# A change to a kernel

A Trainium2 kernel in raw Bass. Each change is traced through the code before it is run; then its result is given, and at the end why.

## The inputs

From the reference program:

~~~python
kernel_name = 'mk_gnn_resnorm_d1_gnn_r8_c1f8e8'
_drawn_inputs = setup_inputs
def setup_inputs(seed: int=0):
    np.random.seed(seed)
    _w = jnp.asarray
    def _rec_inputs():
        import jax
        import jax.numpy as jnp
        _gk = jax.random.key(seed)
        x = -0.0005121 + 1.001 * jax.random.normal(jax.random.fold_in(_gk, 1), (12500, 64), jnp.float32)
        src = jax.random.randint(jax.random.fold_in(_gk, 2), (200000,), 0, 12500, jnp.int32)
        dst = jax.random.randint(jax.random.fold_in(_gk, 3), (200000,), 0, 12500, jnp.int32)
        _o = jnp.argsort(dst, stable=True)
        src = src[_o]
        dst = dst[_o]
        edge_type_64 = jax.random.randint(jax.random.fold_in(_gk, 12), (200000,), 0, 64, jnp.int32)
        return (x, src, dst, edge_type_64)
    x, src, dst, edge_type_64 = _rec_inputs()
    def _L0_gnn_setup():
        import jax, jax.numpy as jnp
        import numpy as np
        N_NODES = 6250
        N_EDGES = 50000
        IN_DIM = 64
        OUT_DIM = 64
        NUM_RELS = 64
        NUM_BASES = 8
        key = jax.random.key(seed)
        k = jax.random.split(key, 8)
        node_feat = jax.random.normal(k[0], (N_NODES, IN_DIM), dtype=jnp.float32)
        src = jax.random.randint(k[1], (N_EDGES,), 0, N_NODES, dtype=jnp.int32)
        dst = jax.random.randint(k[2], (N_EDGES,), 0, N_NODES, dtype=jnp.int32)
        edge_type = jax.random.randint(k[3], (N_EDGES,), 0, NUM_RELS, dtype=jnp.int32)
        bound = 1.0 / np.sqrt(IN_DIM)
        weight = jax.random.uniform(k[4], (NUM_BASES, IN_DIM, OUT_DIM), dtype=jnp.float32, minval=-bound, maxval=bound)
        w_comp = jax.random.uniform(k[5], (NUM_RELS, NUM_BASES), dtype=jnp.float32, minval=-bound, maxval=bound)
        loop_weight = jax.random.uniform(k[6], (IN_DIM, OUT_DIM), dtype=jnp.float32, minval=-bound, maxval=bound)
        bias = jnp.zeros((OUT_DIM,), dtype=jnp.float32)
        return {'node_feat': node_feat, 'weight': weight, 'w_comp': w_comp, 'loop_weight': loop_weight, 'bias': bias, 'src': src, 'dst': dst, 'edge_type': edge_type}
    _L0_gnn_all = _L0_gnn_setup()
    _L0_gnn_in = {k: v for k, v in _L0_gnn_all.items() if k in ('weight', 'w_comp', 'loop_weight', 'bias')}
    del _L0_gnn_all
    return {'x': x, 'src': src, 'dst': dst, 'edge_type_64': edge_type_64, 'L0_gnn_weight': _L0_gnn_in['weight'], 'L0_gnn_w_comp': _L0_gnn_in['w_comp'], 'L0_gnn_loop_weight': _L0_gnn_in['loop_weight'], 'L0_gnn_bias': _L0_gnn_in['bias']}
def setup_inputs(seed=0):
    import zlib
    import numpy as np
    out = dict(_drawn_inputs(seed))
    spreads = {'L0_gnn_bias': (0.0, 0.1)}
    factors = {'L0_gnn_weight': 3.104, 'L0_gnn_w_comp': 3.139}
    for name, (base, spread) in spreads.items():
        noise = np.random.default_rng([zlib.crc32(name.encode()), seed]).standard_normal(out[name].shape)
        drawn = base * np.exp(spread * noise) if base else spread * noise
        out[name] = jnp.asarray(drawn.astype(out[name].dtype))
    for name, factor in factors.items():
        out[name] = (out[name] * factor).astype(out[name].dtype)
    return out
~~~

## The kernel

This version passes the check below. Parts that the changes do not touch are left out, as marked.

~~~python
import concourse.bass as bass
from concourse import mybir
from contextlib import ExitStack
def rgcn_kernel(nc, x, src, dst, etype, weight, w_comp, loop_w, bias, out):
    fp32, bf16, i32 = mybir.dt.float32, mybir.dt.bfloat16, mybir.dt.int32
    ALU, ACT, AX = mybir.AluOpType, mybir.ActivationFunctionType, mybir.AxisListType
    ds = bass.ds
    N, D = x.shape
    E = src.shape[0]
    NB = weight.shape[0]
    NT = w_comp.shape[0]
    P = 128
    D1 = D + 1
    NH = NB // 2
    WIN = 13
    CQ = 4
    QR = 4
    CR = CQ * QR
    ER = P * CR
    NR = -(-E // ER)
    NC = -(-E // P)
    LAST = NR - 1
    EL = E - LAST * ER
    CL = NC - LAST * CR
    NBLK = -(-N // P)
    NPAD = NBLK * P
    HW = NH * WIN
    SW = NB * WIN
    RW = CR * WIN
    FAR = 4096.0
    EPS = 1e-5
    LATE = 2
    assert NR == NBLK and RW <= 512 and CQ * SW <= 512 and NPAD >= N + WIN
    assert 2 * NT == P and 2 * D == P and NH * P <= 512
    def chunks_of(i, q):
        if isinstance(i, int) and i == LAST:
            return max(0, min(CQ, CL - CQ * q))
        return CQ
    def ahead(i, q, by):
        return i + (q + by) // QR, (q + by) % QR
    def exists(i, q):
        return not isinstance(i, int) or (0 <= i <= LAST and chunks_of(i, q) > 0)
    ctx = ExitStack()
    with ctx:
        def sb(name, shape, dt):
            return ctx.enter_context(nc.sbuf_tensor(name, shape, dt))
        def pb(name, shape, dt=fp32):
            return ctx.enter_context(nc.psum_tensor(name, shape, dt))
        def sem(name):
            return ctx.enter_context(nc.semaphore(name))
        def sems(name, n=QR):
            return [sem(f"{name}{j}") for j in range(n)]
        src_nat = sb("src_nat", [NR, ER], i32)
        dst_nat = sb("dst_nat", [NR, ER], i32)
        typ_nat = sb("typ_nat", [NR, ER], i32)
        src_f = sb("src_f", [NR, ER], fp32)
        rel_f = sb("rel_f", [NR, ER], fp32)
        typ_b = sb("typ_b", [NR, ER], bf16)
        src_t = sb("src_t", [P, NR * CR], fp32)
        rel_t = sb("rel_t", [P, NR * CR], fp32)
        lo = sb("lo", [NR, CR], fp32)
        hi = sb("hi", [NR, CR], fp32)
        span = sb("span", [NR, CR], fp32)
        wide = sb("wide", [NR, CR], fp32)
        shift = sb("shift", [NR, CR], fp32)
        lo_i = sb("lo_i", [NR, CR], i32)
        base_row = sb("base_row", [1, NR * CR], i32)
        round_lo = sb("round_lo", [NR, 1], fp32)
        finished_to = sb("finished_to", [P, 1], fp32)
        odd = sb("odd", [NR, 2], fp32)
        odd_i = sb("odd_i", [1, 1], i32)
        iota_p = sb("iota_p", [P, 1], fp32)
        type_p = sb("type_p", [P, 1], fp32)
        type_hi = sb("type_hi", [P, 1], fp32)
        iota_w = sb("iota_w", [P, WIN], fp32)
        ident = sb("ident", [P, P], fp32)
        ident_b = sb("ident_b", [P, P], bf16)
        ones = sb("ones", [P, 1], fp32)
        eps = sb("eps", [P, 1], fp32)
        wc = sb("wc", [P, NB], fp32)
        wc_rest = sb("wc_rest", [P, NB], fp32)
# ... lines 82 to 85 left out
        W = sb("W", [P, NH, D1], fp32)
        count_w = sb("count_w", [P, D1], bf16)
        loop_aug = sb("loop_aug", [D1, D1], fp32)
        acc_aug = sb("acc_aug", [D1, D1], fp32)
        idx = sb("idx", [P, QR, CQ], i32)
# ... lines 91 to 93 left out
        S = sb("S", [P, QR, CQ * SW], fp32)
        Z = sb("Z", [P, NH, RW], fp32)
        acc = sb("acc", [D1, NPAD], fp32)
        xb = sb("xb", [P, D], fp32)
        xbT = sb("xbT", [D1, P], fp32)
# ... lines 99 to 107 left out
        ob = sb("ob", [P, D], fp32)
        g_idx_sb = sb("g_idx_sb", [P, 1], i32)
        g_x = sb("g_x", [P, D], fp32)
        g_mask = sb("g_mask", [P, 1], fp32)
# ... lines 112 to 114 left out
        cf_ps = [pb(f"cf_ps{k}", [P, 512]) for k in range(2)]
        z_ps = [pb(f"z_ps{k}", [P, 512]) for k in range(2)]
        p_ps = pb("p_ps", [P, 512])
        f_ps = pb("f_ps", [P, 512])
        xbT_ps = f_ps[0:D, 0:P]
        fin_ps = f_ps[:, 256:256 + D1]
        def cf_slot(q):
            return cf_ps[q % 2][:, (q // 2) * 64:(q // 2) * 64 + CQ * NB].rearrange("p (c b) -> p c b", b=NB)
        src_in, dst_in, typ_in, w_in = sem("src_in"), sem("dst_in"), sem("typ_in"), sem("w_in")
        pads_set, wc_set, W_set = sem("pads_set"), sem("wc_set"), sem("W_set")
        base_in = sem("base_in")
        pool_const, dve_const = sem("pool_const"), sem("dve_const")
        src_cast, src_tr, src_out = sem("src_cast"), sem("src_tr"), sem("src_out")
        rel_set, rel_tr, rel_out = sem("rel_set"), sem("rel_tr"), sem("rel_out")
        typ_cast, lo_set, odd_set, odd_sum, odd_out = (
            sem("typ_cast"), sem("lo_set"), sem("odd_set"), sem("odd_sum"), sem("odd_out"))
        ident_cast, wc_split = sem("ident_cast"), sem("wc_split")
        step = sem("step")
        acc_zero, acc_zero_act, count_set = sem("acc_zero"), sem("acc_zero_act"), sem("count_set")
        idx_ready, gathered = sems("idx_ready"), sems("gathered")
        typ_spread, type_hot = sems("typ_spread"), sems("type_hot")
        cf_done, s_done, z_done, z_copied = sems("cf_done"), sems("s_done"), sems("z_done"), sems("z_copied")
        node_hot, projected, added = sem("node_hot"), sem("projected"), sem("added")
        x_in, stored = sem("x_in"), sem("stored")
        xbT_done, xbT_copied, accb_done, fin_done = sem("xbT_done"), sem("xbT_copied"), sem("accb_done"), sem("fin_done")
        deg1_done, norm_done, h_done, y_done = sem("deg1_done"), sem("norm_done"), sem("h_done"), sem("y_done")
        stats_done, mv_done, std_done, rstd_done, ob_done = (
            sem("stats_done"), sem("mv_done"), sem("std_done"), sem("rstd_done"), sem("ob_done"))
        waits_passed = sem("waits_passed")
        arrived = sem("arrived")
        g_idx, g_gathered, g_spread, g_hot, g_coef, g_masked, g_scaled, g_diag, g_z, g_zcopied, g_msg, g_added = (
            sem(f"g_{n}") for n in ("idx", "gathered", "spread", "hot", "coef", "masked", "scaled", "diag",
                                    "z", "zcopied", "msg", "added"))
        def load_rows(eng, nat, table, rows, done):
            if rows is None:
                eng.dma_start(nat[LAST:NR, 0:EL], table[LAST * ER:E].rearrange("(p e) -> p e", e=EL)).then_inc(done, 16)
            else:
                a, b = rows
                eng.dma_start(nat[a:b, :], table[a * ER:b * ER].rearrange("(p e) -> p e", e=ER)).then_inc(done, 16)
        PAD0 = LAST // 32 * 32
        def sync_load(sp, k, n):
            rows = N - k * P if isinstance(k, int) and k == NBLK - 1 else P
            sp.wait_ge(y_done, n)
            sp.wait_ge(xbT_done, n)
            sp.dma_start(xb[0:rows, :], x[ds(k * P, rows), :]).then_inc(x_in, 16)
        def sync_store(sp, k, n):
            rows = N - k * P if isinstance(k, int) and k == NBLK - 1 else P
            sp.wait_ge(ob_done, n + 1)
            sp.dma_start(out[ds(k * P, rows), :], ob[0:rows, :]).then_inc(stored, 16)
        def pe_xbT(pe, n):
            pe.wait_ge(x_in, n * 16 + 16)
            pe.wait_ge(xbT_copied, n)
            pe.wait_ge(h_done, n)
            carry_waits(pe)
            nc.tensor.transpose(xbT_ps, xb[:, :], ident[:, :]).then_inc(xbT_done, 1)
        def pe_fin(pe, n):
            pe.wait_ge(accb_done, n + 1)
            pe.wait_ge(xbT_copied, n + 1)
            pe.wait_ge(h_done, n)
            nc.tensor.matmul(fin_ps, accb[:, :], acc_aug[:, :], start=True, stop=False)
            nc.tensor.matmul(fin_ps, xbT[:, :], loop_aug[:, :], start=False, stop=True).then_inc(fin_done, 1)
        def act_xbT(act, n):
            act.wait_ge(xbT_done, n + 1)
            act.wait_ge(fin_done, n)
            nc.scalar.copy(xbT[0:D, :], xbT_ps).then_inc(xbT_copied, 1)
        def act_accb(act, k, n):
            act.wait_ge(fin_done, n)
            nc.scalar.copy(accb[:, :], acc[:, ds(k * P, P)]).then_inc(accb_done, 1)
        def act_relu(act, n):
            act.wait_ge(norm_done, n + 1)
            act.wait_ge(y_done, n)
            nc.scalar.activation(h[:, :], fin_ps[:, 0:D], ACT.Relu, scale=norm[:, :]).then_inc(h_done, 1)
        def act_std(act, n):
            act.wait_ge(mv_done, n + 1)
            act.wait_ge(rstd_done, n)
            nc.scalar.activation(std[:, :], mv[:, 1:2], ACT.Sqrt, bias=eps[:, :]).then_inc(std_done, 1)
        def dve_norm(dve, n):
            dve.wait_ge(fin_done, n + 1)
            dve.wait_ge(h_done, n)
            nc.vector.reciprocal(norm[:, :], fin_ps[:, D:D1]).then_inc(norm_done, 1)
        def dve_layernorm(dve, n):
            dve.wait_ge(h_done, n + 1)
            dve.wait_ge(x_in, n * 16 + 16)
            nc.vector.tensor_tensor(y[:, :], h[:, :], xb[:, :], ALU.add).then_inc(y_done, 1)
            dve.wait_ge(y_done, n + 1)
            nc.vector.bn_stats(stats[:, :], y[:, :]).then_inc(stats_done, 1)
            dve.wait_ge(stats_done, n + 1)
            carry_waits(dve)
            nc.vector.bn_aggr(mv[:, :], stats[:, :]).then_inc(mv_done, 1)
        def dve_out(dve, n):
            dve.wait_ge(std_done, n + 1)
            nc.vector.reciprocal(rstd[:, :], std[:, :]).then_inc(rstd_done, 1)
            dve.wait_ge(rstd_done, n + 1)
            dve.wait_ge(stored, n * 16)
            nc.vector.tensor_scalar(ob[:, :], y[:, :], mv[:, 0:1], rstd[:, :],
                                    ALU.subtract, ALU.mult).then_inc(ob_done, 1)
        def carry_waits(eng):
            eng.sem_inc(waits_passed, 1)
        def general_rounds():
            full = EL // P
            return [(0, LAST, 0, CR, P), (LAST, NR, 0, full, P), (LAST, NR, full, CL, EL - full * P)]
        def general(eng, nloads, body):
            for i0, i1, j0, j1, edges in general_rounds():
                with eng.Fori(i0, i1) as i:
                    with eng.Fori(j0, j1) as j:
                        body(i, j, edges)
        def rendezvous(eng, *made):
            for s in made:
                eng.sem_inc(s, 1)
            eng.drain().then_inc(arrived, 1)
            eng.wait_ge(arrived, 5)
        block = ctx.enter_context(nc.Block())
        @block.sync
        def _(sp):
            load_rows(sp, src_nat, src, (0, PAD0), src_in)
            load_rows(sp, dst_nat, dst, (0, PAD0), dst_in)
            load_rows(sp, typ_nat, etype, (0, PAD0), typ_in)
            for n, (nat, table, done) in enumerate(((src_nat, src, src_in), (dst_nat, dst, dst_in),
                                                    (typ_nat, etype, typ_in))):
                sp.wait_ge(pads_set, n + 1)
                load_rows(sp, nat, table, (PAD0, LAST), done)
                load_rows(sp, nat, table, None, done)
            sp.dma_start(wc[0:NT, 0:NB], w_comp).then_inc(wc_set, 16)
            sp.dma_start(wc[NT:P, 0:NB], w_comp).then_inc(wc_set, 16)
            sp.wait_ge(W_set, 3)
            sp.dma_start(W[0:D, :, 0:D], weight[0:NH].rearrange("b i o -> i b o")).then_inc(w_in, 16)
            sp.dma_start(W[D:P, :, 0:D], weight[NH:NB].rearrange("b i o -> i b o")).then_inc(w_in, 16)
            sp.dma_start(loop_aug[0:D, 0:D], loop_w).then_inc(w_in, 16)
            sp.dma_start(loop_aug[D:D1, 0:D], bias.rearrange("(a o) -> a o", a=1)).then_inc(w_in, 16)
            sp.wait_ge(ident_cast, 2)
            sp.dma_start(acc_aug[D:D1, 0:D], bias.rearrange("(a o) -> a o", a=1)).then_inc(w_in, 16)
            sp.wait_ge(lo_set, 1)
            sp.dma_start(base_row[0:1, :].rearrange("a (r c) -> a r c", c=CR), lo_i[:, :]).then_inc(base_in, 16)
            def finish_round(k):
                sync_load(sp, k, k)
                sync_store(sp, k, k)
            finish_round(0)
            with sp.Fori(1, NBLK - 1) as k:
                finish_round(k)
            finish_round(NBLK - 1)
            sp.wait_ge(stored, 16 * NBLK)
            sp.wait_ge(odd_out, 1)
            redo = sp.value_load(odd_i[0:1, 0:1], min_val=0, max_val=1)
            with sp.If(redo == 1):
                rendezvous(sp)
                with sp.Fori(0, NBLK - 1) as k:
                    sync_load(sp, k, k + NBLK)
                    sync_store(sp, k, k + NBLK)
                sync_load(sp, NBLK - 1, 2 * NBLK - 1)
                sync_store(sp, NBLK - 1, 2 * NBLK - 1)
                sp.wait_ge(stored, 32 * NBLK)
        @block.gpsimd
        def _(pool):
            pool.memset(ident[:, :], 0.0).then_inc(pool_const, 1)
            pool.iota(iota_p[:, :], [[0, 1]], base=0, channel_multiplier=1,
                      allow_small_or_imprecise_dtypes=True).then_inc(pool_const, 1)
            pool.iota(iota_w[:, :], [[1, WIN]], base=0, channel_multiplier=0,
                      allow_small_or_imprecise_dtypes=True).then_inc(pool_const, 1)
            pool.wait_ge(pool_const, 3)
            pool.affine_select(out=ident[:, :], in_=ident[:, :], compare_op=ALU.not_equal, fill=1.0,
                               base=0, pattern=[[-1, P]], channel_multiplier=1).then_inc(pool_const, 1)
            def gather_round(i):
                for q in range(QR):
                    n = chunks_of(i, q)
                    if not n:
                        continue
                    pool.wait_ge(idx_ready[q], i + 1)
                    pool.wait_ge(z_done[q], i)
                    carry_waits(pool)
                    for c in range(n):
                        pool.indirect_dma_start(
                            out=xg[:, q, c, 0:D], out_offset=None, in_=x[:, :],
                            in_offset=bass.IndirectOffsetOnAxis(ap=idx[:, q, c:c + 1], axis=0),
                            bounds_check=last_node, oob_is_err=False).then_inc(gathered[q], 16)
            last_node = pool.to_reg(N - 1)
            gather_round(0)
            with pool.Fori(1, LAST) as i:
                gather_round(i)
            gather_round(LAST)
            pool.wait_ge(odd_out, 1)
            redo = pool.value_load(odd_i[0:1, 0:1], min_val=0, max_val=1)
            with pool.If(redo == 1):
                rendezvous(pool)
                def body(i, j, edges):
                    c = i * CR + j
                    pool.wait_ge(g_idx, c + 2)
                    pool.wait_ge(g_z, c + 1)
                    carry_waits(pool)
                    pool.indirect_dma_start(
                        out=g_x[:, 0:D], out_offset=None, in_=x[:, :],
                        in_offset=bass.IndirectOffsetOnAxis(ap=g_idx_sb[:, :], axis=0),
                        bounds_check=last_node, oob_is_err=False).then_inc(g_gathered, 16)
                general(pool, 0, body)
        @block.scalar
        def _(act):
            act.wait_ge(src_in, 48)
            QE = CQ * P
            for q in range(QR):
                nc.scalar.copy(src_f[:, q * QE:(q + 1) * QE], src_nat[:, q * QE:(q + 1) * QE]).then_inc(src_cast, 1)
                if q == 0:
                    act.wait_ge(src_tr, 1)
                    tr = z_ps[0][:, 0:CQ * NR].rearrange("p (c r) -> p r c", c=CQ)
                    nc.scalar.copy(idx[:, 0, :], tr[:, 0, :]).then_inc(idx_ready[0], 1)
            src_v = src_t[:, :].rearrange("p (r c) -> p r c", c=CR)
            for q in range(QR):
                act.wait_ge(src_tr, q + 1)
                tr = z_ps[q % 2][:, 0:CQ * NR].rearrange("p (c r) -> p r c", c=CQ)
                if q:
                    nc.scalar.copy(idx[:, q, :], tr[:, 0, :]).then_inc(idx_ready[q], 1)
                nc.scalar.copy(src_v[:, :, q * CQ:(q + 1) * CQ], tr).then_inc(src_out, 1)
            act.wait_ge(typ_in, 48)
            nc.scalar.copy(typ_b[:, :], typ_nat[:, :]).then_inc(typ_cast, 1)
            act.wait_ge(acc_zero, 1)
            half = NPAD // 2
            nc.scalar.copy(acc[:, half:NPAD], acc[:, 0:half]).then_inc(acc_zero_act, 1)
            def edge_round(i, finish):
                for q in range(QR):
                    n = chunks_of(i, q)
                    if not n:
                        continue
                    if finish and q == 2:
                        act.wait_ge(added, i * CR)
                        act_accb(act, i - LATE, i - LATE)
                        act_xbT(act, i - LATE)
                    if not (isinstance(i, int) and i == LAST):
                        act.wait_ge(gathered[q], i * (16 * CQ) + 16 * CQ)
                        if isinstance(i, int) and i == 0:
                            act.wait_ge(src_out, QR)
                        nc.scalar.copy(idx[:, q, :], src_t[:, ds(i * CR + (CR + q * CQ), CQ)]).then_inc(idx_ready[q], 1)
                    act.wait_ge(z_done[q], i + 1)
                    nc.scalar.copy(
                        Z[:, :, q * CQ * WIN:(q * CQ + n) * WIN].rearrange("p b (c w) -> p b c w", w=WIN),
                        z_ps[q % 2][:, 0:n * HW].rearrange("p (c b w) -> p b c w", b=NH, w=WIN),
                    ).then_inc(z_copied[q], 1)
                if finish:
                    act_relu(act, i - LATE)
                    act_std(act, i - LATE)
# ... lines 352 to 364 left out
            with act.If(redo == 1):
                rendezvous(act, g_idx, g_zcopied)
                def body(i, j, edges):
                    c = i * CR + j
                    act.wait_ge(g_z, c + 1)
                    nc.scalar.copy(g_idx_sb[:, :], src_t[:, ds(c, 1)]).then_inc(g_idx, 1)
                    act.wait_ge(g_z, c + 2)
                    nc.scalar.copy(Z[:, :, :].rearrange("p b w -> p (b w)")[:, 0:NH * P],
                                   z_ps[0][:, 0:NH * P]).then_inc(g_zcopied, 1)
                general(act, 0, body)
                act.wait_ge(g_added, E + 1)
# ... lines 376 to 378 left out
                    act_relu(act, k + NBLK)
                    act_std(act, k + NBLK)
        @block.vector
        def _(dve):
            nsteps = [0]
            def then(ins):
                nsteps[0] += 1
                ins.then_inc(step, 1)
                dve.wait_ge(step, nsteps[0])
            nc.vector.memset(src_nat[PAD0:NR, EL:ER], 0).then_inc(pads_set, 1)
            nc.vector.memset(dst_nat[PAD0:NR, EL:ER], N - 1).then_inc(pads_set, 1)
            nc.vector.memset(typ_nat[PAD0:NR, EL:ER], NT).then_inc(pads_set, 1)
            nc.vector.memset(W[:, :, :], 0.0).then_inc(W_set, 1)
            nc.vector.memset(loop_aug[:, :], 0.0).then_inc(W_set, 1)
            nc.vector.memset(ones[:, :], 1.0)
            nc.vector.memset(eps[:, :], EPS)
            nc.vector.memset(count_w[:, 0:D], 0.0)
            nc.vector.memset(count_w[:, D:D1], 1.0).then_inc(count_set, 1)
            dve.wait_ge(W_set, 2)
            nc.vector.memset(loop_aug[D:D1, D:D1], 1.0).then_inc(W_set, 1)
            nc.vector.memset(xbT[D:D1, :], 1.0)
            nc.vector.memset(xb[:, :], 0.0)
            dve.wait_ge(dst_in, 48)
            dv = dst_nat[:, :].rearrange("r (c e) -> r c e", e=P)
            nc.vector.tensor_reduce(lo[:, :], dv, AX.X, ALU.min)
            then(nc.vector.tensor_reduce(hi[:, :], dv, AX.X, ALU.max))
            nc.vector.tensor_copy(lo_i[:, :], lo[:, :]).then_inc(lo_set, 1)
            then(nc.vector.tensor_tensor(span[:, :], hi[:, :], lo[:, :], ALU.subtract))
            then(nc.vector.tensor_scalar(wide[:, :], span[:, :], float(WIN), None, ALU.is_ge))
            then(nc.vector.scalar_tensor_tensor(out=shift[:, :], in0=wide[:, :], scalar=-FAR, in1=lo[:, :],
                                                op0=ALU.mult, op1=ALU.add))
            rv = rel_f[:, :].rearrange("r (c e) -> r c e", e=P)
            for q in range(QR):
                cs = slice(q * CQ, (q + 1) * CQ)
                nc.vector.tensor_tensor(rv[:, cs, :], dv[:, cs, :],
                                        shift[:, cs].unsqueeze(2).broadcast_to([NR, CQ, P]),
                                        ALU.subtract).then_inc(rel_set, 1)
            dve.wait_ge(pool_const, 4)
            nc.vector.tensor_copy(ident_b[:, :], ident[:, :]).then_inc(ident_cast, 1)
            nc.vector.tensor_copy(acc_aug[:, :], ident[0:D1, 0:D1]).then_inc(ident_cast, 1)
            then(nc.vector.tensor_scalar(type_hi[:, :], iota_p[:, :], float(NT), -float(NT), ALU.is_ge, ALU.mult))
            then(nc.vector.tensor_tensor(type_p[:, :], iota_p[:, :], type_hi[:, :], ALU.add))
            dve.wait_ge(wc_set, 32)
            then(nc.vector.tensor_copy(wc_hi[:, :], wc[:, :]))
            then(nc.vector.tensor_tensor(wc_rest[:, :], wc[:, :], wc_hi[:, :], ALU.subtract))
            nc.vector.tensor_copy(wc_a[0:NT, :], wc_hi[0:NT, :])
            then(nc.vector.tensor_copy(wc_a[NT:P, :], wc_rest[NT:P, :]))
            then(nc.vector.tensor_copy(wc_b[:, :], wc_rest[:, :]))
            then(nc.vector.tensor_tensor(wc_low[:, :], wc_rest[:, :], wc_b[:, :], ALU.subtract))
            then(nc.vector.memset(wc_b[:, :], 0.0))
            nc.vector.tensor_copy(wc_b[0:NT, :], wc_low[0:NT, :]).then_inc(wc_split, 1)
            rel_v = rel_t[:, :].rearrange("p (r c) -> p r c", c=CR)
            for q in range(QR):
                dve.wait_ge(rel_tr, q + 1)
                last = nc.vector.tensor_copy(
                    rel_v[:, :, q * CQ:(q + 1) * CQ],
                    (z_ps[0] if q % 2 else p_ps)[:, 0:CQ * NR].rearrange("p (c r) -> p r c", c=CQ)).then_inc(rel_out, 1)
            def nodes(i):
                n = sum(chunks_of(i, q) for q in range(QR))
                nc.vector.tensor_tensor(
                    node_1h[:, ds(i * RW, n * WIN)].rearrange("p (c w) -> p c w", w=WIN),
                    iota_w[:, :].unsqueeze(1).broadcast_to([P, n, WIN]),
                    rel_t[:, ds(i * CR, n)].unsqueeze(2).broadcast_to([P, n, WIN]),
                    ALU.is_equal).then_inc(node_hot, 1)
            def hot(i, q):
                if not exists(i, q):
                    return
                n = chunks_of(i, q)
                before, qb = ahead(i, q, -2)
                dve.wait_ge(typ_spread[q], i + 1)
                if exists(before, qb):
                    dve.wait_ge(cf_done[qb], before + 1)
                nc.vector.tensor_scalar(type_1h[:, q % 2, 0:n * P], typ_ps[q % 2][:, 0:n * P], type_p[:, :], None,
                                        ALU.is_equal).then_inc(type_hot[q], 1)
            def spread(i, q):
                if not exists(i, q):
                    return
                n = chunks_of(i, q)
                before, qb = ahead(i, q, -QR)
                dve.wait_ge(cf_done[q], i + 1)
                dve.wait_ge(node_hot, i + 1)
                if exists(before, qb):
                    dve.wait_ge(z_done[q], i)
                nc.vector.tensor_tensor(
                    S[:, q, 0:n * SW].rearrange("p (c b w) -> p c b w", b=NB, w=WIN),
                    node_1h[:, ds(i * RW + q * CQ * WIN, n * WIN)].rearrange("p (c w) -> p c w", w=WIN)
                    .unsqueeze(2).broadcast_to([P, n, NB, WIN]),
                    cf_slot(q)[:, 0:n, :].unsqueeze(3).broadcast_to([P, n, NB, WIN]),
                    ALU.mult).then_inc(s_done[q], 1)
            def edge_round(i, finish):
                for q in range(QR):
                    hot(*ahead(i, q, 3))
                    if q == 1 and not (isinstance(i, int) and i == LAST):
                        nodes(i + 1)
                    spread(*ahead(i, q, 2))
                    if q < 2 and not (isinstance(i, int) and i == 0):
                        add_chunks(i - 1, q * 2 * CQ, (q + 1) * 2 * CQ)
                    if finish and q == 2:
                        dve_norm(dve, i - LATE)
                if finish:
                    dve_layernorm(dve, i - LATE)
                    dve_out(dve, i - LATE)
            def add_chunks(r, first, end):
                dve.wait_ge(projected, r + 1)
                for g in range(first, end, CQ):
                    m = min(CQ, end - g)
                    _, bases = nc.values_load_multi_w_load_instructions(
                        base_row[0:1, ds(r * CR + g, m)], [mybir.EngineType.DVE], min_val=0, max_val=N - 1,
                        skip_runtime_bounds_check_because="a chunk's smallest destination is a node's number")
                    for c in range(m):
                        at = acc[:, ds(bases[c], WIN)]
                        dve.wait_ge(added, r * CR + (g + c))
                        nc.vector.tensor_tensor(at, p_ps[0:D1, (g + c) * WIN:(g + c + 1) * WIN], at,
                                                ALU.add).then_inc(added, 1)
            half = NPAD // 2
            nc.vector.memset(acc[:, 0:half], 0.0).then_inc(acc_zero, 1)
            dve.wait_ge(rel_out, QR)
            nodes(0)
            hot(0, 0)
            hot(0, 1)
            spread(0, 0)
            hot(0, 2)
            spread(0, 1)
            edge_round(0, False)
            dve.wait_ge(base_in, 16)
            then(nc.vector.tensor_reduce(round_lo[:, :], lo[:, :], AX.X, ALU.min))
            then(nc.vector.tensor_scalar(finished_to[:, :], iota_p[:, :], float(P), -float((LATE - 1) * P), ALU.mult, ALU.add))
            nc.vector.tensor_tensor(odd[:, 0:1], round_lo[:, :], finished_to[0:NR, :], ALU.is_lt)
            nc.vector.tensor_reduce(odd[:, 1:2], wide[:, :], AX.X, ALU.max).then_inc(odd_set, 1)
            dve.wait_ge(odd_sum, 1)
            nc.vector.tensor_scalar(odd_i[:, :], f_ps[0:1, 0:1], 0.0, None, ALU.is_gt).then_inc(odd_out, 1)
            dve.wait_ge(acc_zero_act, 1)
            for i in range(1, LATE + 1):
                edge_round(i, i >= LATE)
# ... lines 513 to 521 left out
            with dve.If(redo == 1):
                rendezvous(dve, g_hot, g_masked, g_scaled, g_diag, g_added)
                diag = S[:, :, :].rearrange("p q s -> p (q s)")[:, 0:NB * P].rearrange("p (b e) -> p b e", e=P)
                def body(i, j, edges):
# ... lines 526 to 534 left out
                    dve.wait_ge(g_scaled, c + 2)
                    nc.vector.tensor_scalar(g_count[:, :], ident[:, :], g_mask[:, :], None, ALU.mult)
                    nc.vector.tensor_tensor(diag, ident[:, :].unsqueeze(1).broadcast_to([P, NB, P]),
                                            g_cf[:, :].unsqueeze(2).broadcast_to([P, NB, P]),
                                            ALU.mult).then_inc(g_diag, 1)
                    dve.wait_ge(g_msg, c + 2)
                    carry_waits(dve)
                    with dve.Fori(0, edges) as e:
                        _, (node,) = nc.values_load_multi_w_load_instructions(
                            dst[ds(c * P + e, 1)].unsqueeze(0), [mybir.EngineType.DVE], min_val=0, max_val=N - 1,
                            skip_runtime_bounds_check_because="a destination is a node's number")
                        at = acc[:, ds(node, 1)]
                        dve.wait_ge(g_added, c * P + e + 1)
                        nc.vector.tensor_tensor(at, f_ps[0:D1, ds(e, 1)], at, ALU.add).then_inc(g_added, 1)
                general(dve, 0, body)
                with dve.Fori(0, NBLK) as k:
                    dve_norm(dve, k + NBLK)
                    dve_layernorm(dve, k + NBLK)
                    dve_out(dve, k + NBLK)
        @block.tensor
        def _(pe):
            pe.wait_ge(pool_const, 4)
            for q in range(QR):
                pe.wait_ge(src_cast, q + 1)
                if q >= 2:
                    pe.wait_ge(src_out, q - 1)
                for c in range(CQ):
                    j = q * CQ + c
                    last = nc.tensor.transpose(z_ps[q % 2][:, c * NR:(c + 1) * NR], src_f[:, j * P:(j + 1) * P],
                                               ident[0:NR, 0:NR])
                last.then_inc(src_tr, 1)
            for q in range(QR):
                pe.wait_ge(rel_set, q + 1)
                if q == 1:
                    pe.wait_ge(src_out, QR)
                if q >= 2:
                    pe.wait_ge(rel_out, q - 1)
                for c in range(CQ):
                    j = q * CQ + c
                    last = nc.tensor.transpose((z_ps[0] if q % 2 else p_ps)[:, c * NR:(c + 1) * NR],
                                               rel_f[:, j * P:(j + 1) * P], ident[0:NR, 0:NR])
                last.then_inc(rel_tr, 1)
            pe.wait_ge(typ_cast, 1)
            pe.wait_ge(ident_cast, 2)
            pe.wait_ge(wc_split, 1)
            pe.wait_ge(rel_out, QR)
            pe.wait_ge(w_in, 80)
            def types(i, q):
                if not exists(i, q):
                    return
                n = chunks_of(i, q)
                before, qb = ahead(i, q, -2)
                if exists(before, qb):
                    pe.wait_ge(type_hot[qb], before + 1)
                nc.tensor.matmul(typ_ps[q % 2][:, 0:n * P], ident_b[0:NR, ds(i, 1)].to_broadcast([NR, P]),
                                 typ_b[:, q * CQ * P:(q * CQ + n) * P], start=True, stop=True).then_inc(typ_spread[q], 1)
            def coefs(i, q):
                if not exists(i, q):
                    return
                n = chunks_of(i, q)
                before, qb = ahead(i, q, -QR)
                pe.wait_ge(type_hot[q], i + 1)
                if exists(before, qb):
                    pe.wait_ge(s_done[q], i)
                for c in range(n):
                    one_hot = type_1h[:, q % 2, c * P:(c + 1) * P]
                    nc.tensor.matmul(cf_slot(q)[:, c, :], one_hot, wc_a[:, :], start=True, stop=False)
                    last = nc.tensor.matmul(cf_slot(q)[:, c, :], one_hot, wc_b[:, :], start=False, stop=True)
                last.then_inc(cf_done[q], 1)
            def sums(i, q):
                if not exists(i, q):
# ... lines 606 to 612 left out
                for c in range(n):
                    for half in range(2):
                        last = nc.tensor.matmul(z_ps[q % 2][half * D:(half + 1) * D, c * HW:(c + 1) * HW], xg[:, q, c, :],
                                                S[:, q, c * SW + half * HW:c * SW + (half + 1) * HW],
                                                start=True, stop=True)
                last.then_inc(z_done[q], 1)
            def edge_round(i, finish):
                for q in range(QR):
                    types(*ahead(i, q, 3))
                    coefs(*ahead(i, q, 2))
                    if q == 0 and not (isinstance(i, int) and i == 0):
                        project(i - 1, CR)
                    if finish and q == 2:
                        pe_xbT(pe, i - LATE)
                    sums(i, q)
                    if finish and q == 2:
                        pe_fin(pe, i - LATE)
            def project(r, n):
                for q in range(-(-n // CQ)):
                    pe.wait_ge(z_copied[q], r + 1)
                if not (isinstance(r, int) and r == 0):
                    pe.wait_ge(added, r * CR)
                for b in range(NH):
                    nc.tensor.matmul(p_ps[0:D1, 0:n * WIN], W[:, b, :], Z[:, b, 0:n * WIN],
                                     start=(b == 0), stop=False)
                pe.wait_ge(node_hot, r + 1)
                whole = n if n == CR else EL // P
                last = nc.tensor.matmul(p_ps[0:D1, 0:whole * WIN], count_w[:, :], node_1h[:, ds(r * RW, whole * WIN)],
                                        start=False, stop=(whole == n))
                if whole < n:
                    rest = EL - whole * P
                    last = nc.tensor.matmul(p_ps[0:D1, whole * WIN:n * WIN], count_w[0:rest, :],
                                            node_1h[0:rest, r * RW + whole * WIN:r * RW + n * WIN],
                                            start=False, stop=True)
                last.then_inc(projected, 1)
            pe.wait_ge(count_set, 1)
            types(0, 0)
            types(0, 1)
            coefs(0, 0)
            types(0, 2)
            coefs(0, 1)
            edge_round(0, False)
            pe.wait_ge(odd_set, 1)
            nc.tensor.matmul(f_ps[0:1, 0:1], odd[:, 0:1], ones[0:NR, :], start=True, stop=False)
            nc.tensor.matmul(f_ps[0:1, 0:1], odd[:, 1:2], ones[0:NR, :], start=False, stop=True).then_inc(odd_sum, 1)
            pe.wait_ge(odd_out, 1)
            for i in range(1, LATE + 1):
                edge_round(i, i >= LATE)
            with pe.Fori(LATE + 1, LAST) as i:
                edge_round(i, True)
            edge_round(LAST, True)
# ... lines 664 to 668 left out
            with pe.If(redo == 1):
# ... lines 670 to 672 left out
                def body(i, j, edges):
                    c = i * CR + j
                    pe.wait_ge(g_hot, c + 1)
                    nc.tensor.matmul(typ_ps[0][:, 0:P], ident_b[0:NR, ds(i, 1)].to_broadcast([NR, P]),
                                     typ_b[:, ds(j * P, P)], start=True, stop=True).then_inc(g_spread, 1)
                    pe.wait_ge(g_hot, c + 2)
                    pe.wait_ge(g_scaled, c + 1)
# ... lines 680 to 685 left out
                    for half in range(2):
                        last = nc.tensor.matmul(z_ps[0][half * D:(half + 1) * D, 0:NH * P], g_x[:, :],
                                                diag[:, half * NH * P:(half + 1) * NH * P], start=True, stop=True)
                    last.then_inc(g_z, 1)
                    pe.wait_ge(g_zcopied, c + 2)
                    pe.wait_ge(g_added, c * P + 1)
# ... lines 692 to 701 left out
_INS = ["x", "src", "dst", "edge_type_64", "L0_gnn_weight", "L0_gnn_w_comp", "L0_gnn_loop_weight", "L0_gnn_bias"]
def kernel(**inputs):
# ... lines 704 to 708 left out
    for name in _INS:
        a = np.ascontiguousarray(inputs[name])
        arrays[f"in_{name}"] = a
        args.append(nc.dram_tensor(f"in_{name}", a.shape, mybir.dt.from_np(a.dtype), kind="ExternalInput").ap())
    args.append(nc.dram_tensor("out_0", inputs["x"].shape, mybir.dt.float32, kind="ExternalOutput").ap())
# ... lines 714 to 716 left out
~~~

## The check

Each version is built for the chip and then run in the instruction-level simulator with its race detector on. The run must end, and the outputs must be finite and agree with the reference within bounds. A version can fail by a data race, a semaphore race, a deadlock, NaN or inf, wrong values, a read of memory that it has not written, or a refusal by the build. The simulator fills memory that was never written with NaN and refuses most reads of bytes that still belong to an earlier tile.

## Change 1, to the kernel above

~~~diff
--- before.py
+++ after.py
@@ -54,6 +54,9 @@
         dst_nat = sb("dst_nat", [NR, ER], i32)
         typ_nat = sb("typ_nat", [NR, ER], i32)
         src_f = sb("src_f", [NR, ER], fp32)
+        src0_nat = sb("src0_nat", [CR, P], i32)
+        src0_f = sb("src0_f", [CR, P], fp32)
+        zero = sb("zero", [D1, 1], fp32)
         rel_f = sb("rel_f", [NR, ER], fp32)
         typ_b = sb("typ_b", [NR, ER], bf16)
         src_t = sb("src_t", [P, NR * CR], fp32)
@@ -124,13 +127,14 @@
         pads_set, wc_set, W_set = sem("pads_set"), sem("wc_set"), sem("W_set")
         base_in = sem("base_in")
         pool_const, dve_const = sem("pool_const"), sem("dve_const")
+        src0_in, src0_cast, src0_tr = sem("src0_in"), sem("src0_cast"), sem("src0_tr")
         src_cast, src_tr, src_out = sem("src_cast"), sem("src_tr"), sem("src_out")
         rel_set, rel_tr, rel_out = sem("rel_set"), sem("rel_tr"), sem("rel_out")
         typ_cast, lo_set, odd_set, odd_sum, odd_out = (
             sem("typ_cast"), sem("lo_set"), sem("odd_set"), sem("odd_sum"), sem("odd_out"))
         ident_cast, wc_split = sem("ident_cast"), sem("wc_split")
         step = sem("step")
-        acc_zero, acc_zero_act, count_set = sem("acc_zero"), sem("acc_zero_act"), sem("count_set")
+        acc_zero_act, zero_set, count_set = sem("acc_zero_act"), sem("zero_set"), sem("count_set")
         idx_ready, gathered = sems("idx_ready"), sems("gathered")
         typ_spread, type_hot = sems("typ_spread"), sems("type_hot")
         cf_done, s_done, z_done, z_copied = sems("cf_done"), sems("s_done"), sems("z_done"), sems("z_copied")
@@ -226,17 +230,17 @@
         block = ctx.enter_context(nc.Block())
         @block.sync
         def _(sp):
-            load_rows(sp, src_nat, src, (0, PAD0), src_in)
-            load_rows(sp, dst_nat, dst, (0, PAD0), dst_in)
-            load_rows(sp, typ_nat, etype, (0, PAD0), typ_in)
-            for n, (nat, table, done) in enumerate(((src_nat, src, src_in), (dst_nat, dst, dst_in),
-                                                    (typ_nat, etype, typ_in))):
+            sp.dma_start(src0_nat[:, :], src[0:ER].rearrange("(c e) -> c e", e=P)).then_inc(src0_in, 16)
+            for n, (nat, table, done) in enumerate(((dst_nat, dst, dst_in), (typ_nat, etype, typ_in),
+                                                    (src_nat, src, src_in))):
+                load_rows(sp, nat, table, (0, PAD0), done)
                 sp.wait_ge(pads_set, n + 1)
                 load_rows(sp, nat, table, (PAD0, LAST), done)
                 load_rows(sp, nat, table, None, done)
             sp.dma_start(wc[0:NT, 0:NB], w_comp).then_inc(wc_set, 16)
             sp.dma_start(wc[NT:P, 0:NB], w_comp).then_inc(wc_set, 16)
             sp.wait_ge(W_set, 3)
+            sp.wait_ge(count_set, 4)
             sp.dma_start(W[0:D, :, 0:D], weight[0:NH].rearrange("b i o -> i b o")).then_inc(w_in, 16)
             sp.dma_start(W[D:P, :, 0:D], weight[NH:NB].rearrange("b i o -> i b o")).then_inc(w_in, 16)
             sp.dma_start(loop_aug[0:D, 0:D], loop_w).then_inc(w_in, 16)
@@ -286,6 +290,11 @@
                             out=xg[:, q, c, 0:D], out_offset=None, in_=x[:, :],
                             in_offset=bass.IndirectOffsetOnAxis(ap=idx[:, q, c:c + 1], axis=0),
                             bounds_check=last_node, oob_is_err=False).then_inc(gathered[q], 16)
+            pool.memset(W[:, :, :], 0.0).then_inc(W_set, 1)
+            pool.memset(loop_aug[:, :], 0.0).then_inc(W_set, 1)
+            pool.memset(count_w[:, 0:D], 0.0).then_inc(count_set, 1)
+            pool.memset(count_w[:, D:D1], 1.0).then_inc(count_set, 1)
+            pool.memset(xb[:, :], 0.0).then_inc(count_set, 1)
             last_node = pool.to_reg(N - 1)
             gather_round(0)
             with pool.Fori(1, LAST) as i:
@@ -307,26 +316,20 @@
                 general(pool, 0, body)
         @block.scalar
         def _(act):
+            act.wait_ge(zero_set, 1)
+            half = NPAD // 2
+            nc.scalar.copy(acc[:, half:NPAD], zero[:, :].to_broadcast([D1, NPAD - half])).then_inc(acc_zero_act, 1)
+            act.wait_ge(typ_in, 48)
+            nc.scalar.copy(typ_b[:, :], typ_nat[:, :]).then_inc(typ_cast, 1)
             act.wait_ge(src_in, 48)
             QE = CQ * P
             for q in range(QR):
                 nc.scalar.copy(src_f[:, q * QE:(q + 1) * QE], src_nat[:, q * QE:(q + 1) * QE]).then_inc(src_cast, 1)
-                if q == 0:
-                    act.wait_ge(src_tr, 1)
-                    tr = z_ps[0][:, 0:CQ * NR].rearrange("p (c r) -> p r c", c=CQ)
-                    nc.scalar.copy(idx[:, 0, :], tr[:, 0, :]).then_inc(idx_ready[0], 1)
             src_v = src_t[:, :].rearrange("p (r c) -> p r c", c=CR)
             for q in range(QR):
                 act.wait_ge(src_tr, q + 1)
                 tr = z_ps[q % 2][:, 0:CQ * NR].rearrange("p (c r) -> p r c", c=CQ)
-                if q:
-                    nc.scalar.copy(idx[:, q, :], tr[:, 0, :]).then_inc(idx_ready[q], 1)
                 nc.scalar.copy(src_v[:, :, q * CQ:(q + 1) * CQ], tr).then_inc(src_out, 1)
-            act.wait_ge(typ_in, 48)
-            nc.scalar.copy(typ_b[:, :], typ_nat[:, :]).then_inc(typ_cast, 1)
-            act.wait_ge(acc_zero, 1)
-            half = NPAD // 2
-            nc.scalar.copy(acc[:, half:NPAD], acc[:, 0:half]).then_inc(acc_zero_act, 1)
             def edge_round(i, finish):
                 for q in range(QR):
                     n = chunks_of(i, q)
@@ -385,19 +388,20 @@
                 nsteps[0] += 1
                 ins.then_inc(step, 1)
                 dve.wait_ge(step, nsteps[0])
-            nc.vector.memset(src_nat[PAD0:NR, EL:ER], 0).then_inc(pads_set, 1)
+            nc.vector.memset(zero[:, :], 0.0).then_inc(zero_set, 1)
             nc.vector.memset(dst_nat[PAD0:NR, EL:ER], N - 1).then_inc(pads_set, 1)
             nc.vector.memset(typ_nat[PAD0:NR, EL:ER], NT).then_inc(pads_set, 1)
-            nc.vector.memset(W[:, :, :], 0.0).then_inc(W_set, 1)
-            nc.vector.memset(loop_aug[:, :], 0.0).then_inc(W_set, 1)
+            dve.wait_ge(src0_in, 16)
+            nc.vector.tensor_copy(src0_f[:, :], src0_nat[:, :]).then_inc(src0_cast, 1)
+            nc.vector.memset(src_nat[PAD0:NR, EL:ER], 0).then_inc(pads_set, 1)
+            nc.vector.memset(xbT[D:D1, :], 1.0).then_inc(count_set, 1)
+            dve.wait_ge(src0_tr, 1)
+            for q in range(QR):
+                nc.vector.tensor_copy(idx[:, q, :], z_ps[0][:, q * CQ:(q + 1) * CQ]).then_inc(idx_ready[q], 1)
+            nc.vector.memset(eps[:, :], EPS)
             nc.vector.memset(ones[:, :], 1.0)
-            nc.vector.memset(eps[:, :], EPS)
-            nc.vector.memset(count_w[:, 0:D], 0.0)
-            nc.vector.memset(count_w[:, D:D1], 1.0).then_inc(count_set, 1)
             dve.wait_ge(W_set, 2)
             nc.vector.memset(loop_aug[D:D1, D:D1], 1.0).then_inc(W_set, 1)
-            nc.vector.memset(xbT[D:D1, :], 1.0)
-            nc.vector.memset(xb[:, :], 0.0)
             dve.wait_ge(dst_in, 48)
             dv = dst_nat[:, :].rearrange("r (c e) -> r c e", e=P)
             nc.vector.tensor_reduce(lo[:, :], dv, AX.X, ALU.min)
@@ -432,7 +436,7 @@
                 dve.wait_ge(rel_tr, q + 1)
                 last = nc.vector.tensor_copy(
                     rel_v[:, :, q * CQ:(q + 1) * CQ],
-                    (z_ps[0] if q % 2 else p_ps)[:, 0:CQ * NR].rearrange("p (c r) -> p r c", c=CQ)).then_inc(rel_out, 1)
+                    (f_ps if q % 2 else p_ps)[:, 0:CQ * NR].rearrange("p (c r) -> p r c", c=CQ)).then_inc(rel_out, 1)
             def nodes(i):
                 n = sum(chunks_of(i, q) for q in range(QR))
                 nc.vector.tensor_tensor(
@@ -490,8 +494,6 @@
                         dve.wait_ge(added, r * CR + (g + c))
                         nc.vector.tensor_tensor(at, p_ps[0:D1, (g + c) * WIN:(g + c + 1) * WIN], at,
                                                 ALU.add).then_inc(added, 1)
-            half = NPAD // 2
-            nc.vector.memset(acc[:, 0:half], 0.0).then_inc(acc_zero, 1)
             dve.wait_ge(rel_out, QR)
             nodes(0)
             hot(0, 0)
@@ -500,6 +502,7 @@
             hot(0, 2)
             spread(0, 1)
             edge_round(0, False)
+            then(nc.vector.memset(acc[:, 0:NPAD // 2], 0.0))
             dve.wait_ge(base_in, 16)
             then(nc.vector.tensor_reduce(round_lo[:, :], lo[:, :], AX.X, ALU.min))
             then(nc.vector.tensor_scalar(finished_to[:, :], iota_p[:, :], float(P), -float((LATE - 1) * P), ALU.mult, ALU.add))
@@ -554,6 +557,18 @@
         @block.tensor
         def _(pe):
             pe.wait_ge(pool_const, 4)
+            pe.wait_ge(src0_cast, 1)
+            nc.tensor.transpose(z_ps[0][:, 0:CR], src0_f[:, :], ident[0:CR, 0:CR]).then_inc(src0_tr, 1)
+            for q in range(QR):
+                pe.wait_ge(rel_set, q + 1)
+                if q >= 2:
+                    pe.wait_ge(rel_out, q - 1)
+                for c in range(CQ):
+                    j = q * CQ + c
+                    last = nc.tensor.transpose((f_ps if q % 2 else p_ps)[:, c * NR:(c + 1) * NR],
+                                               rel_f[:, j * P:(j + 1) * P], ident[0:NR, 0:NR])
+                last.then_inc(rel_tr, 1)
+            pe.wait_ge(idx_ready[QR - 1], 1)
             for q in range(QR):
                 pe.wait_ge(src_cast, q + 1)
                 if q >= 2:
@@ -563,17 +578,6 @@
                     last = nc.tensor.transpose(z_ps[q % 2][:, c * NR:(c + 1) * NR], src_f[:, j * P:(j + 1) * P],
                                                ident[0:NR, 0:NR])
                 last.then_inc(src_tr, 1)
-            for q in range(QR):
-                pe.wait_ge(rel_set, q + 1)
-                if q == 1:
-                    pe.wait_ge(src_out, QR)
-                if q >= 2:
-                    pe.wait_ge(rel_out, q - 1)
-                for c in range(CQ):
-                    j = q * CQ + c
-                    last = nc.tensor.transpose((z_ps[0] if q % 2 else p_ps)[:, c * NR:(c + 1) * NR],
-                                               rel_f[:, j * P:(j + 1) * P], ident[0:NR, 0:NR])
-                last.then_inc(rel_tr, 1)
             pe.wait_ge(typ_cast, 1)
             pe.wait_ge(ident_cast, 2)
             pe.wait_ge(wc_split, 1)
@@ -645,12 +649,13 @@
                                             node_1h[0:rest, r * RW + whole * WIN:r * RW + n * WIN],
                                             start=False, stop=True)
                 last.then_inc(projected, 1)
-            pe.wait_ge(count_set, 1)
+            pe.wait_ge(count_set, 4)
             types(0, 0)
             types(0, 1)
             coefs(0, 0)
             types(0, 2)
             coefs(0, 1)
+            pe.wait_ge(src_out, QR)
             edge_round(0, False)
             pe.wait_ge(odd_set, 1)
             nc.tensor.matmul(f_ps[0:1, 0:1], odd[:, 0:1], ones[0:NR, :], start=True, stop=False)
~~~

### Trace

1. Hunks in order.
 - Buffers: new `src0_nat` [16,128] i32, `src0_f` [16,128] fp32, `zero` [65,1].
 - Semaphores: new `src0_in`, `src0_cast`, `src0_tr`, `zero_set`; `acc_zero` goes.
 - Sync: a load of `src[0:2048]` into `src0_nat`; table order becomes dst, typ, src; extra wait `count_set` 4.
 - GpSimd: memsets of `W`, `loop_aug`, `count_w` (two), `xb`.
 - ScalarE: upper half of `acc` from `zero`, then `typ_b`, then the src casts; no more `idx` copies for round 0.
 - VectorE: pads reordered, `src0_f`, four `idx` copies from `z_ps[0]`; `rel_t` copies from `p_ps`/`f_ps`; lower `acc` memset after `edge_round(0, False)`.
 - TensorE: src0 transpose, then rel transposes, then src transposes; waits `idx_ready[3]` 1, `count_set` 4, `src_out` 4.

2. Constants: NR = NBLK = 98, LAST = 97, EL = 1344, CL = 11, PAD0 = 96, NPAD = 12544, half 6272, CQ*NR = 392 columns (1568 bytes, one bank).

3. Do the pads still precede the row loads? VectorE raises `pads_set` for dst (1), typ (2), src (3), matching the new loop's `sp.wait_ge(pads_set, n + 1)`. Loads of rows 96 and 97 follow their own pad; rows 0:96 are disjoint. Each table gets three DMAs, so 48 is the total, and it carries the pad's order to the reader. Closed.

4. Can the start cycle? The third `pads_set` needs `src0_in` 16, and that DMA is the first on the sync queue, with no wait. VectorE then waits `src0_tr`; TensorE needs `pool_const` 4 and `src0_cast`. The Pool block reaches `pool_const` 4 waiting only on its own constants. No cycle.

5. Is round 0's index right? Row c of `src0_nat` holds edges c*128 to c*128+127. `transpose(z_ps[0][:, 0:CR], src0_f, ident[0:CR, 0:CR])` gives [128,16], column c = chunk c. For q = 0, columns 0:4 go to `idx[:, 0, :]`; q = 3 takes 12:16. Numbers below 12500 are exact in fp32. VectorE may read fp32 PSUM and write i32 SBUF. All 16 columns are written before the read by `src0_tr`. Values match the removed `tr[:, 0, :]`.

6. `idx_ready[q]` now has two producers, VectorE first and ScalarE later. Can ScalarE's increment meet a wait for 1? Its first copy to `idx[:, q, :]` follows `act.wait_ge(gathered[q], 64)`, and those gathers follow Pool's `wait_ge(idx_ready[q], 1)`. For TensorE's `wait_ge(idx_ready[QR - 1], 1)`, ScalarE's increment also needs `src_out`, which needs `src_tr`, issued after that wait. So only VectorE's increment serves either wait, and the write of `idx` is ordered after the gather's read. Closed.

7. `z_ps[0]`: the src transposes overwrite columns 0:392 after `idx_ready[3]` reaches 1. The four reads are on VectorE's strict FIFO, and the fourth's completion covers the earlier three. For q = 2, `src_out` 1 protects `z_ps[0]`; q = 3 with `src_out` 2 protects `z_ps[1]`.

8. `f_ps` for rel: q = 0 writes `p_ps`, q = 1 `f_ps`, q = 2 waits `rel_out` 1, q = 3 waits `rel_out` 2. VectorE reads q = 0, 1, 2, 3 from p, f, p, f, each after `rel_tr` q+1. At q = 1 TensorE writes `f_ps` while VectorE reads `p_ps`, another bank. The next user of `f_ps` is the `odd` matmul, after `pe.wait_ge(rel_out, QR)`. Closed.

9. The old order let the `rel_out` wait also free `z_ps[0]` after the src reads. What now protects ScalarE's last reads from `sums(0, 0)`? `types` and `coefs` in the prologue use `typ_ps` and `cf_ps`; `pe.wait_ge(src_out, QR)` stands before `edge_round(0, False)`. It closes both z banks.

10. Does TensorE's order wait forever? `rel_set` needs `dst_in` and, before it, `W_set` 2 from Pool. `rel_out` 1 needs VectorE past `wc_set` 32; sync issues the wc loads after `pads_set` 3, already raised. Src transposes need `src_cast`, behind ScalarE's `zero_set`, `typ_in`, `src_in`, none of which depends on TensorE's later work. `w_in` 80 needs `W_set` 3, `count_set` 4, `ident_cast` 2; VectorE reaches `ident_cast` before its `rel_tr` waits. No cycle.

11. `W_set`: Pool gives 1 and 2, VectorE waits 2 before its corner write `loop_aug[D:D1, D:D1]`, then 3. The two writers of that corner are ordered, and sync waits 3. `count_set`: Pool gives three, VectorE one with the `xbT` memset; both waits are for the total 4, so no partial set meets them. That covers `count_w` for `project`, `xbT` row 64 for `pe_fin`, and `xb`.

12. `xb` was cleared by VectorE, now by Pool. Could the clear hit the first x load? Sync waits `count_set` 4 long before `finish_round(0)`. Pool's memsets touch disjoint SBUF bytes and no PSUM, so the Trainium skill's GPSIMD warning about cross-core reads is not in play.

13. `acc`: ScalarE reads `zero[:, :].to_broadcast([D1, 6272])` after `zero_set`, writes columns 6272:12544. VectorE clears 0:6272 with `then`, which waits. The first add is in `edge_round(1, ...)`, after that and after `acc_zero_act` 1; VectorE's `edge_round(0)` adds nothing. `act_accb` starts at i = 2 behind `added` 32. Closed.

14. `typ_b`: `typ_in` 48 precedes the cast, `typ_cast` precedes `types`. `ones` and `eps` are still written early on VectorE's FIFO, before `odd_set` and `mv_done`.

15. Space: growth is about 1 KiB per partition; the large printed buffers (tables 57 KiB with transposed copies, `acc` 49 KiB, S and Z 10 KiB) plus bf16 `node_1h` (about 40 KiB, bf16 taken from its pairing with `count_w`) stay well below the roughly 208 KiB usable. PSUM gains nothing.

16. Left-out lines include parts of `sums`, `body` and `kernel`; whether one names `acc_zero` or VectorE's removed `half` cannot be seen. The printed uses are all rewritten.

17. Forecast: no fault was met. The riskiest new access is the reuse of `z_ps[0]` by three phases (src0, src, sums), closed by `pe.wait_ge(idx_ready[QR - 1], 1)` and `pe.wait_ge(src_out, QR)`. The version should pass.

Verdict before the run: it passes the check (chance of passing: 88 in 100).

### Result

The version passed the check.

## Why change 1 passed

A near version failed with a data race:

~~~text
PsumBankConflict: PSUM bank conflict (core 0): PE WRITE(z_ps0) and the earlier Activation READ(z_ps0) both use PSUM bank 4, partitions 0-31, and nothing orders them: the earlier instruction is Activation instruction #9 and engine PE is only synchronized with Activation instructions through #8.
Prior Instruction I-349 : ACT TensorCopy wait:S[src_tr]>=3 out=[dt.float32@src_t_set+8:[[1568, 128], [16, 98], [1, 4]]] in=[dt.float32@z_ps0_set:[[512, 128], [1, 98], [98, 4]]]  update:S[src_out]++1
[cut]
~~~

From that version to this one:

~~~diff
--- before.py
+++ after.py
@@ -656,4 +656,5 @@
             types(0, 2)
             coefs(0, 1)
+            pe.wait_ge(src_out, QR)
             edge_round(0, False)
             pe.wait_ge(odd_set, 1)
~~~

The version holds because TensorE is ordered behind all four ScalarE reads of the src transposes before `sums` reuses the z banks.

In the old code, `pe.wait_ge(src_out, QR)` at `q == 1` of the rel loop did this. The change moves rel to `f_ps`/`p_ps`, puts it before src and drops that wait. The remaining src loop waits only `src_out` 1 and 2. `pe.wait_ge(src_out, QR)` before `edge_round(0, False)` restores the order.

The near version lacks only that line. Its message names the Activation read with `src_tr` >= 3, output offset 8 in `src_t`, input `z_ps0`: the q = 2 copy. Counting ScalarE: `acc` copy 1, `typ_b` 2, casts 3 to 6, q = 0 is 7, q = 1 is 8, q = 2 is 9. "Synchronized through #8" equals `src_out` 2, the last wait in the src loop. The PE write is likely the first matmul of `sums(0, 0)`; the message does not name it.

The rule comes from the message and the Trainium skill's PSUM page: two engines must not use one bank and quadrant at once, so an ordering is needed. The wait for 4 covers q = 2 and q = 3, hence both banks.

On a chip. No chip run of this version is shown, and a pass in the simulator leaves that open.

The trace in hindsight. The forecast was right. Step 9 decided it.

Step 9 is false in "The old order let the `rel_out` wait also free `z_ps[0]` after the src reads": the src reads were covered by `pe.wait_ge(src_out, QR)` at `q == 1`, and `rel_out` covered the rel reads.

Step 15 is false in "57 KiB": five tables of 8192 bytes, `typ_b` 4096 and two transposed tables of 6272 make 57600 bytes, 56.25 KiB. Its `node_1h` size rests on a guessed type, though the build settles the space.

Step 16's doubt about unseen uses of `acc_zero` or `half` is settled by the pass. Step 9 did not need the unseen waits of `sums`, since the new wait precedes the whole round.

To carry over. When a PE setup loop is reordered or moved to other PSUM banks, list each wait that went with the old loop and check that the last reads of the old banks by another engine are still waited for before the next PE write there; waits inside a two-bank loop that only cover the read two steps back, like `src_out` 1 and 2 here, leave its last two reads uncovered.
